# A change to a kernel

A Trainium2 kernel in raw Bass. Each change is traced through the code before it is run; then its result is given, and at the end why.

## The inputs

From the reference program:

~~~python
kernel_name = 'mk_prb_d1_jaxref_r4_77c99b'
_drawn_inputs = setup_inputs
def setup_inputs(seed: int=0):
    np.random.seed(seed)
    _w = jnp.asarray
    def _L0_attn_setup():
        import jax, jax.numpy as jnp
        import numpy as np
        B, N, D = (2, 512, 256)
        H, WS = (16, 128)
        DH = D // H
        HALF = WS // 2
        key = jax.random.key(seed)
        ks = jax.random.split(key, 5)
        return {'x': jax.random.normal(ks[0], (B, N, D), dtype=jnp.float32), 'Wqkv': jax.random.normal(ks[1], (D, 3 * D), dtype=jnp.float32) * 0.02, 'bqkv': jax.random.normal(ks[2], (3 * D,), dtype=jnp.float32) * 0.02, 'Wout': jax.random.normal(ks[3], (D, D), dtype=jnp.float32) * 0.02, 'bout': jax.random.normal(ks[4], (D,), dtype=jnp.float32) * 0.02}
    _L0_attn_in = _L0_attn_setup()
    def _L0_ffn_setup():
        import jax, jax.numpy as jnp
        import numpy as np
        NEG_INF = -1e+30
        def _moe_forward(x, router_w, router_b, w1, b1, w2, b2, top_k=2):
            B, S, D = x.shape
            E = router_w.shape[1]
            logits = jnp.einsum('bsd,de->bse', x, router_w) + router_b
            top_vals, top_idx = jax.lax.top_k(logits, top_k)
            keep = jax.nn.one_hot(top_idx, E, dtype=logits.dtype).sum(-2) > 0
            sparse_logits = jnp.where(keep, logits, NEG_INF)
            gating = jax.nn.softmax(sparse_logits, axis=-1)
            xf = x.reshape(-1, D)
            gf = gating.reshape(-1, E)
            h = jax.nn.relu(jnp.einsum('td,edh->eth', xf, w1) + b1[:, None, :])
            y = jnp.einsum('eth,ehd->etd', h, w2) + b2[:, None, :]
            out = jnp.einsum('etd,te->td', y, gf)
            return out.reshape(B, S, D)
        key = jax.random.key(seed)
        ks = jax.random.split(key, 5)
        B, S, D, E, H = (2, 512, 256, 8, 1024)
        scale = 0.02
        return {'x': jax.random.normal(ks[0], (B, S, D), dtype=jnp.float32), 'router_w': jax.random.normal(ks[1], (D, E), dtype=jnp.float32) * scale, 'router_b': jnp.zeros((E,), dtype=jnp.float32), 'w1': jax.random.normal(ks[2], (E, D, H), dtype=jnp.float32) * scale, 'b1': jnp.zeros((E, H), dtype=jnp.float32), 'w2': jax.random.normal(ks[3], (E, H, D), dtype=jnp.float32) * scale, 'b2': jnp.zeros((E, D), dtype=jnp.float32)}
    _L0_ffn_in = _L0_ffn_setup()
    _d = {'L0_attn_x': _L0_attn_in['x'], 'L0_attn_Wqkv': _L0_attn_in['Wqkv'], 'L0_attn_bqkv': _L0_attn_in['bqkv'], 'L0_attn_Wout': _L0_attn_in['Wout'], 'L0_attn_bout': _L0_attn_in['bout'], 'L0_ffn_router_w': _L0_ffn_in['router_w'], 'L0_ffn_router_b': _L0_ffn_in['router_b'], 'L0_ffn_w1': _L0_ffn_in['w1'], 'L0_ffn_b1': _L0_ffn_in['b1'], 'L0_ffn_w2': _L0_ffn_in['w2'], 'L0_ffn_b2': _L0_ffn_in['b2']}
    _x0 = _d['L0_attn_x']
    _d['L0_attn_x'] = jax.random.normal(jax.random.fold_in(jax.random.key(seed), 1), (8, 512, 256), dtype=_x0.dtype)
    del _x0
    return _d
def setup_inputs(seed=0):
    import zlib
    import numpy as np
    out = dict(_drawn_inputs(seed))
    spreads = {'L0_ffn_router_b': (0.0, 0.303), 'L0_ffn_b1': (0.0, 0.537), 'L0_ffn_b2': (0.0, 0.1)}
    factors = {'L0_attn_Wqkv': 6.085, 'L0_attn_bqkv': 7.665, 'L0_attn_Wout': 5.009, 'L0_attn_bout': 2.933}
    for name, (base, spread) in spreads.items():
        noise = np.random.default_rng([zlib.crc32(name.encode()), seed]).standard_normal(out[name].shape)
        drawn = base * np.exp(spread * noise) if base else spread * noise
        out[name] = jnp.asarray(drawn.astype(out[name].dtype))
    for name, factor in factors.items():
        out[name] = (out[name] * factor).astype(out[name].dtype)
    return out
~~~

## The kernel

This version passes the check below. Parts that the changes do not touch are left out, as marked.

~~~python
import math
from contextlib import ExitStack
import concourse.bass as bass
from concourse import mybir
from concourse.alu_op_type import AluOpType as ALU
F32 = mybir.dt.float32
F32R = mybir.dt.float32r
I32 = mybir.dt.int32
U32 = mybir.dt.uint32
ACT = mybir.ActivationFunctionType
AX = mybir.AxisListType.X
P = 128
B, N, D = 8, 512, 256
T = B * N
H, DH = 16, 16
HALF = 64
E, F = 8, 1024
DC = D // P
FC = F // P
TB = N // P
NT = T // P
HC = P // DH
# ... lines 23 to 26 left out
SLOTS = STEPS * ROWS
HT = SLOTS // P
EPS = 1e-5
GP = 2
# ... lines 31 to 33 left out
QW = N + HALF
SENT = -(-2 * NT // (B - 2))
LAST_SENT = 2 * NT - SENT * (B - 3)
QK_SPLIT = 4 * 2 * DC * N
SCALE = -DH ** -0.5
FAR = 3.0e38
ds = bass.ds
# ... lines 41 to 45 left out
        self.w1, self.b1_cols, self.w2, self.b2 = (inputs[n] for n in ("w1", "b1_cols", "w2", "b2"))
START = 1
def start(eng, sems):
    for sem in sems:
        eng.sem_inc(sem, START)
def load_stack(sp, g, b, n):
# ... lines 52 to 54 left out
    for h in range(2):
        for at, q, k in ((0, g.hi_rows, g.hi_rows), (1, g.hi_rows, g.lo_rows), (2, g.lo_rows, g.hi_rows)):
            rows = slice(h * HALF + at * DH, h * HALF + (at + 1) * DH)
# ... lines 58 to 63 left out
def norm_project(nc, g):
    with ExitStack() as ctx:
        def sb(name, shape, dt=F32):
            return ctx.enter_context(nc.sbuf_tensor(name, shape, dt))
        by = {"sp": [], "pool": [], "v": [], "act": [], "pe": []}
        def sem(name, engine):
            by[engine].append(ctx.enter_context(nc.semaphore(name)))
            return by[engine][-1]
        ps = ctx.enter_context(nc.psum_tensor("ps_project", [P, 8, 512], F32))
# ... lines 73 to 116 left out
        s_qkstore = g.s_qkstore
# ... lines 118 to 120 left out
        bank_t, bank_qk, bank_v = (0, 1), (2, 3), 4
        qk_hi = g.pool[:, 0:2 * 2 * DC * N].rearrange("p (r m n) -> p r m n", r=2, m=2 * DC)
        qk_lo = g.pool[:, 2 * 2 * DC * N:4 * 2 * DC * N].rearrange("p (r m n) -> p r m n", r=2, m=2 * DC)
        x_rows = g.x.rearrange("b (t p) d -> b p t d", p=P)
# ... lines 125 to 136 left out
        with nc.Block() as block:
            @block.sync
            def _(sp):
# ... lines 140 to 159 left out
                def batch(b, par):
                    for half in range(2):
                        m = slice(half * DC, (half + 1) * DC)
                        sp.wait_ge(s_qklo, 4 * b + DC * half + DC + QK0)
                        sp.sem_inc(g.tick, 1)
                        for split, of in ((g.hi_dram, qk_hi), (g.lo_dram, qk_lo)):
                            sp.dma_start(split[ds(b, 1), m].rearrange("b m p n -> (b p) m n"),
                                         of[:, par, m]).then_inc(s_qkstore[par], 16)
                        if half == 0 and more(b, 1):
                            sp.wait_ge(s_xn, b + 2 + START)
                            sp.sem_inc(g.tick, 1)
                            if more(b, 3):
                                sp.wait_ge(s_x, 16 * b + 48 + START)
                                sp.sem_inc(g.tick, 1)
                                load(b + 3, 1 - par)
                            sp.wait_ge(s_xnout, 16 * b + 16 + START)
                            sp.sem_inc(g.tick, 1)
                            store_xn(b + 1, 1 - par)
# ... lines 178 to 232 left out
            def _(v):
# ... lines 234 to 282 left out
                def batch(b, par):
                    for m in range(2 * DC):
                        if m == DC + 1 and more(b, 1):
                            lo_of_tokens(b + 1, 1 - par)
                        v.wait_ge(s_qkhi, 4 * b + m + 1 + START)
                        v.scalar_tensor_tensor(out=qk_lo[:, par, m].bitcast(F32R), in0=ps[:, bank_qk[m % 2], :],
                                               scalar=b_s[:, m:m + 1], in1=qk_hi[:, par, m],
                                               op0=ALU.add, op1=ALU.subtract).then_inc(s_qklo, 1)
                        if m == 0 and more(b, 1):
                            inverse_root(b + 1)
                        if m == 1 and more(b, 2):
                            statistics(b + 2, par)
                        if m >= DC:
                            n = m - DC
                            v.wait_ge(s_vhi, 2 * b + n + 1 + START)
                            v.tensor_tensor(g.v_of(b, 1, 2 * n).bitcast(F32R), v_tiles(n),
                                            g.v_of(b, 0, 2 * n), ALU.subtract).then_inc(s_vlo, 1)
                    lg_ps = ps[:, bank_v:bank_v + TB, D:D + 2 * E]
                    v.tensor_tensor(lg[:], lg_ps[:, :, E:2 * E],
                                    rb[:].unsqueeze(1).to_broadcast([P, TB, E]), ALU.add
                                    ).then_inc(s_lglo, 1)
                    v.wait_ge(s_lglo, b + 1 + START)
                    v.tensor_tensor(g.logits[:, ds(b * TB, TB), :], lg_ps[:, :, 0:E], lg[:], ALU.add
                                    ).then_inc(s_lgout, 1)
                each_batch(v, batch)
                v.wait_ge(s_lgout, B + START)
            @block.scalar
            def _(act):
# ... lines 311 to 314 left out
                def hi_of_tokens(b, ring):
                    for c in range(DC):
                        act.wait_ge(s_tr, 2 * b + c + 1 + START)
                        act.activation(xt_hi[:, ring, c], ps[:, bank_t[c], :], ACT.Copy).then_inc(s_hi, 1)
                def norm(b, ring, fresh=False):
                    act.wait_ge(s_rstd, b + 1 + START)
                    if not fresh:
                        act.wait_ge(s_tr, 2 * b - 2 + START)
                        act.sem_inc(g.tick, 1)
# ... lines 324 to 338 left out
                def batch(b, par):
                    for m in range(2 * DC):
                        if m == DC + 1 and more(b, 1):
                            hi_of_tokens(b + 1, 1 - par)
                        act.wait_ge(s_qk, 4 * b + m + 1 + START)
                        if m == 0:
                            act.wait_ge(s_qkstore[par], 32 * (b - par) + START)
                            act.sem_inc(g.tick, 1)
                        act.activation(qk_hi[:, par, m].bitcast(F32R), ps[:, bank_qk[m % 2], :], ACT.Identity,
                                       bias=b_s[:, m:m + 1]).then_inc(s_qkhi, 1)
                        if m == 0 and more(b, 1):
                            variance_root(b + 1)
                        if m == 1 and more(b, 1):
                            norm(b + 1, 1 - par)
                        if m >= DC:
                            n = m - DC
                            act.wait_ge(s_v, 2 * b + n + 1 + START)
                            act.activation(g.v_of(b, 0, 2 * n).bitcast(F32R), v_tiles(n), ACT.Copy).then_inc(s_vhi, 1)
                each_batch(act, batch)
            @block.tensor
            def _(pe):
# ... lines 360 to 370 left out
                def values(b, hi, lo, t):
                    n = 0
                    for c in range(DC):
                        for xx, w, end in ((hi, w_hi, WIDE), (hi, w_lo, 3 * D), (lo, w_hi, WIDE)):
                            ins = pe.matmul(ps[:, bank_v + t, 0:end - 2 * D], xx[:, c, t * P:(t + 1) * P],
                                            w[:, c, 2 * D:end], start=(n == 0), stop=(n == 5),
                                            skip_group_check=True)
# ... lines 378 to 380 left out
                def batch(b, par):
                    hi, lo = xt_hi[:, par], xt_lo[:, par]
                    pe.wait_ge(s_lo, 2 * b + 2 + START)
                    pe.sem_inc(g.tick, 1)
                    for m in range(2 * DC):
                        pe.wait_ge(s_qklo, 4 * b + m - 1 + QK0)
                        n = 0
                        for c in range(DC):
                            for w, xx in ((w_hi, hi), (w_hi, lo), (w_lo, hi)):
                                ins = pe.matmul(ps[:, bank_qk[m % 2], :], w[:, c, m * P:(m + 1) * P],
                                                xx[:, c, :], start=(n == 0), stop=(n == 5))
                                n += 1
                        ins.then_inc(s_qk, 1)
                        if m == 1:
                            pe.wait_ge(s_vlo, 2 * b + START)
                            pe.sem_inc(g.tick, 1)
                            pe.wait_ge(s_lgout, b + START)
                        if m in (1, 2):
                            values(b, hi, lo, m - 1)
                        if m == 2 and more(b, 1):
                            transpose_tokens(b + 1, 1 - par)
                    values(b, hi, lo, 2)
                    values(b, hi, lo, 3)
                each_batch(pe, batch)
def attend(nc, g):
    with ExitStack() as ctx:
        def sb(name, shape, dt=F32):
            return ctx.enter_context(nc.sbuf_tensor(name, shape, dt))
        by = {"sp": [], "pool": [], "v": [], "act": [], "pe": []}
        def sem(name, engine):
            by[engine].append(ctx.enter_context(nc.semaphore(name)))
            return by[engine][-1]
# ... lines 413 to 415 left out
        ps = ctx.enter_context(nc.psum_tensor("ps_attend", [P, 8, 512], F32))
        wo_hi = sb("wo_hi", [P, DC, D], F32R)
        wo_lo = sb("wo_lo", [P, DC, D], F32R)
        b_o = sb("b_o", [P, D])
# ... lines 420 to 434 left out
        part = sb("part", [P, 2, 2, NT])
        expert_f = sb("expert_f", [P, STEPS])
        pick, rest, tied, both = g.pick, g.rest, g.tied, g.both
        in_tile, count, through, earlier, placed, passed = (
            g.in_tile, g.count, g.through, g.earlier, g.placed, g.passed)
# ... lines 440 to 443 left out
        xb = sb("xb", [P, TB, D])
        low = sb("low", [P, WT, TB])
        total = sb("total", [P, DC, TB, HC])
        inv_s = sb("inv_s", [P, TB, HC])
        inv = sb("inv", [P, TB, HC, DH])
        inv_t = sb("inv_t", [P, N])
        pt = sb("pt", [P, 2, 2, SPAN], F32R)
        a_hi = sb("a_hi", [P, DC, N], F32R)
        a_lo = sb("a_lo", [P, DC, N], F32R)
        entry = sb("entry_b", [P, SENT, 2])
        entry_at = sb("entry_at_b", [P, SENT], U32)
# ... lines 455 to 462 stand in the diff
        s_top = sem("s_top", "v")
        s_pick = sem("s_pick", "v")
        s_gap = sem("s_gap", "v")
        s_ratio = sem("s_ratio", "act")
# ... lines 467 to 469 left out
        s_vm = sem("s_vm", "pool")
# ... lines 471 to 478 left out
        s_invt = sem("s_invt", "pe")
        s_inv = sem("s_inv", "pool")
        s_invs = sem("s_invs", "act")
        s_a = sem("s_a", "v")
# ... lines 483 to 490 stand in the diff
        bank_s, bank_t, bank_o, bank_m = ((0, 1), (2, 3)), (4, 5), 6, 7
        heads = DC * HC
        x_rows = g.x.rearrange("b (t p) d -> b p t d", p=P)
        out_rows = g.out.rearrange("b (t p) d -> b p t d", p=P)
        def at_tile(i):
            return slice(W * i, W * i + (P if i == TB - 1 else W))
        def each_batch(eng, batch):
            batch(0, True, False)
            with eng.Fori(1, B - 1) as b:
                batch(b, False, False)
            batch(B - 1, False, True)
        with nc.Block() as block:
            @block.sync
            def _(sp):
                start(sp, by["sp"])
                sp.dma_start(wo_raw, g.Wout.rearrange("(c p) n -> p c n", p=P)).then_inc(s_in, 16)
                sp.dma_start(b_o[:], g.bout.partition_broadcast(P)).then_inc(s_in, 16)
                sp.dma_start(b_v[:], g.bqkv[2 * D:3 * D].rearrange("(c p) -> p c", p=P),
                             allow_slow_non_contiguous=True).then_inc(s_in, 16)
                def next_stack(b, n):
# ... lines 511 to 558 stand in the diff
                start(pool, by["pool"])
                def copy_entries(b, sent):
                    tiles = ds((b - 2) * SENT, sent)
                    pool.tensor_copy(entry[:, 0:sent], g.entry[:].rearrange("p t k w -> p (t k) w")[:, tiles, :]
                                     ).then_inc(s_entry, 1)
# ... lines 564 to 566 left out
                    pool.sem_inc(g.tick, 1)
                def send(at):
                    pool.indirect_dma_start(
                        g.table_dram, bass.IndirectOffsetOnAxis(ap=entry_at[:, at:at + 1], axis=0),
                        entry[:, at, :], None, bounds_check=SLOTS - 1, oob_is_err=False).then_inc(s_sent, 16)
                def repeat_inverse(u):
# ... lines 573 to 583 stand in the diff
                    pool.sem_inc(g.tick, 1)
                    pool.tensor_tensor(a_lo[:, c], inv_t[:], a_hi[:, c].bitcast(F32), ALU.subtract).then_inc(s_alo, 1)
                def batch(b, first, last):
                    second = isinstance(b, int) and b == 1
                    for n in range(heads):
                        m, j, ring = heads * b + n, n % HC, n % 2
                        if not (first and n < 2):
                            pool.wait_ge(s_pv, m - 1 + START)
                            pool.sem_inc(g.tick, 1)
                        old = DH * ((j - 2) % HC)
                        pool.memset(v_m[:, ring, :, :, old:old + DH].rearrange("p h t d -> p (h t) d").bitcast(F32), 0.0)
                        pool.tensor_copy(v_m[:, ring, :, :, DH * j:DH * (j + 1)].rearrange("p h t d -> p (h t) d"),
                                         g.v_chunk(b, n // HC)[:, :, DH * j:DH * (j + 1)]
# ... lines 597 to 604 stand in the diff
                            sent = LAST_SENT if last else SENT
                            if n == 2:
                                copy_entries(b, sent)
                            if 2 <= n < 2 + sent:
                                send(n - 2)
# ... lines 610 to 630 stand in the diff
                def mask(b, k, half, fresh=False):
                    m, ring = heads * b + k, k % WT
                    if half == 0:
                        v.wait_ge(s_s, m + 1 + START)
                        if not fresh:
                            v.wait_ge(s_t, 2 * (m - WT + 1) + START)
                            v.sem_inc(g.tick, 1)
                    for i in (2 * half, 2 * half + 1):
                        cols = at_tile(i)
                        bank = bank_s[k % 2][i // 2]
                        ins = v.tensor_tensor_reduce(
                            out=wt[:, ring, cols], in0=ps[:, bank, cols.start % 512:(cols.stop - 1) % 512 + 1],
                            in1=edge[:] if i == TB - 1 else band[:], scale=1.0, scalar=FAR, op0=ALU.add, op1=ALU.min,
# ... lines 644 to 646 left out
                def lo_of_weights(b, k, h):
                    m, (hi, lo) = heads * b + k, (pt[:, k % 2, 0], pt[:, k % 2, 1])
                    f, l = h * 512, min(SPAN, h * 512 + 512)
                    v.wait_ge(s_phi, 2 * m + h + 1 + START)
                    v.tensor_tensor(lo[:, f:l], ps[:, bank_t[h], 0:l - f], hi[:, f:l].bitcast(F32),
                                    ALU.subtract).then_inc(s_plo, 1)
                def invert(b, c, fresh):
                    u = 2 * b + c
                    v.wait_ge(s_exp, heads * b + HC * (c + 1) + START)
                    if not fresh:
                        v.wait_ge(s_inv, u + START)
                    v.reciprocal(inv_s[:], total[:, c]).then_inc(s_rec, 1)
                def normalise(u):
                    v.wait_ge(s_pv, HC * (u + 1) + START)
# ... lines 661 to 667 stand in the diff
                def per_tile(a):
                    return a.unsqueeze(2).to_broadcast([P, NT, E])
                order = g.expert_rank.unsqueeze(1).to_broadcast([P, NT, E])
                def find_top(n, part):
                    left = g.logits if n == 0 else rest
                    if part == 0:
# ... lines 674 to 676 left out
                    elif part == 1:
# ... lines 678 to 681 left out
                    else:
# ... lines 683 to 685 left out
                        if n == 0:
                            v.scalar_tensor_tensor(out=rest, in0=pick[:, 0], scalar=-FAR, in1=left,
                                                   op0=ALU.mult, op1=ALU.add).then_inc(s_top, 1)
                            v.wait_ge(s_top, 6 + START)
                        else:
                            v.tensor_tensor(ratio[:], top[:, 1, :], top[:, 0, :], ALU.subtract).then_inc(s_gap, 1)
                            v.tensor_tensor(both, pick[:, 0], pick[:, 1], ALU.add).then_inc(s_pick, 1)
# ... lines 693 to 719 left out
                def place_tokens():
                    v.wait_ge(s_rank, 8 + START)
                    v.tensor_tensor(earlier, in_tile, through.rearrange("p e t -> p t e"), ALU.add).then_inc(s_rank, 1)
# ... lines 723 to 729 left out
                    v.tensor_reduce(slot[:].rearrange("p k t -> p (k t)"), placed.rearrange("p k t e -> p (k t) e"),
                                    AX, ALU.add).then_inc(s_rank, 1)
                def write_entries():
# ... lines 733 to 738 left out
                    v.tensor_copy(part[:], part_i[:]).then_inc(s_rank, 1)
# ... lines 740 to 743 left out
                    v.tensor_scalar(denom[:], ratio[:], 1.0, None, ALU.add).then_inc(s_rank, 1)
# ... lines 745 to 751 left out
                def name_steps():
# ... lines 753 to 756 left out
                    v.tensor_reduce(expert_f[:], passed, AX, ALU.add).then_inc(s_rank, 1)
                    v.wait_ge(s_rank, 19 + START)
                    v.tensor_scalar(g.step_expert[:], expert_f[:], float(E - 1), None, ALU.min)
                for k in range(WT - 1):
                    for half in range(2):
                        mask(0, k, half, True)
                def batch(b, first, last):
                    second = isinstance(b, int) and b == 1
                    for n in range(heads):
                        if n % HC == HC - 1:
# ... lines 767 to 774 stand in the diff
                        if first and n == 14:
                            count_tokens()
                        if second and n == 3:
                            place_experts()
                        if second and n == 5:
                            place_tokens()
                        if second and n == 11:
                            write_entries()
                        if second and n == 13:
                            name_steps()
                        for half in range(2):
                            lo_of_weights(b, n, half)
                            if not (last and n + 3 >= heads):
                                mask(b, n + 3, half, first and n == 0)
                        if first and n == 3:
                            v.wait_ge(s_wohi, 1 + START)
                            v.tensor_tensor(wo_lo[:], wo_raw, wo_hi[:].bitcast(F32), ALU.subtract
                                            ).then_inc(s_wolo, 1)
                            v.wait_ge(s_bias, 1 + START)
                            v.tensor_tensor(b_o[:], b_o[:], ps[:, bank_m, 0:D], ALU.add).then_inc(s_bo, 1)
                batch(0, True, False)
                batch(1, False, False)
                with v.Fori(2, B - 1) as b:
                    batch(b, False, False)
                batch(B - 1, False, True)
                normalise(2 * B - 1)
                add_projected(B - 1, 0)
                add_projected(B - 1, 1, bank_t[0])
            @block.scalar
            def _(act):
                start(act, by["act"])
                def exponentials(b, k, half):
                    m, c, j, ring = heads * b + k, k // HC % DC, k % HC, k % WT
                    if j == 0 and half == 0 and k:
                        act.wait_ge(s_rec, 2 * b + k // HC - 1 + START)
                    act.wait_ge(s_low, 2 * m + half + 1 + START)
                    for i in (2 * half, 2 * half + 1):
# ... lines 812 to 814 left out
                    if half:
                        ins.then_inc(s_exp, 1)
                def hi_of_weights(b, k, fresh):
                    m = heads * b + k
                    if not fresh:
                        act.wait_ge(s_pv, m - 1 + START)
                    for h in range(2):
                        act.wait_ge(s_t, 2 * m + h + 1 + START)
                        f, l = h * 512, min(SPAN, h * 512 + 512)
                        act.activation(pt[:, k % 2, 0, f:l], ps[:, bank_t[h], 0:l - f], ACT.Copy).then_inc(s_phi, 1)
                def inverse_out(u, fresh):
                    act.wait_ge(s_invt, u + 1 + START)
                    if not fresh:
                        act.wait_ge(s_alo, u + START)
                    act.activation(inv_t[:, HALF:N], ps[:, bank_m, 0:N - HALF], ACT.Copy)
                    act.activation(inv_t[:, 0:HALF], ps[:, bank_m, N - HALF:N], ACT.Copy).then_inc(s_invs, 1)
# ... lines 831 to 833 left out
                def batch(b, first, last):
                    for n in range(heads):
                        hi_of_weights(b, n, first and n < 2)
                        if not (last and n + 1 >= heads):
                            exponentials(b, n + 1, 1)
                        if n % HC == 0 and not (first and n == 0):
                            inverse_out(2 * b + n // HC - 1, first and n == HC)
                        if first and n == 13:
                            act.wait_ge(s_gap, 1 + START)
                            act.activation(ratio[:], ratio[:], ACT.Exp).then_inc(s_ratio, 1)
                        if first and n == 2:
                            act.wait_ge(s_in, 48 + START)
                            act.activation(wo_hi[:], wo_raw, ACT.Copy).then_inc(s_wohi, 1)
                        if not (last and n + 2 >= heads):
                            exponentials(b, n + 2, 0)
# ... lines 849 to 851 left out
            def _(pe):
                start(pe, by["pe"])
                def scores(b, k, fresh=False):
# ... lines 855 to 860 left out
                    at = (2 * GP * (group % 2) + 2 * a + h) * QW
# ... lines 862 to 880 left out
                def weighted_values(b, k):
                    m, j, ring = heads * b + k, k % HC, k % 2
                    pe.wait_ge(s_vm, m + 1 + START)
                    pe.wait_ge(s_plo, 2 * m + 2 + START)
                    if j == 0:
                        pe.wait_ge(s_a, 2 * b + k // HC + START)
                    hi, lo = pt[:, ring, 0], pt[:, ring, 1]
                    for t, (a, z, o) in enumerate(((3 * HALF, 3 * P, 0), (3 * P, 5 * P, HALF),
                                                   (5 * P, 7 * P, 3 * HALF), (0, 3 * HALF, 5 * HALF))):
                        for p, (vv, w) in enumerate(((0, hi), (0, lo), (1, hi))):
                            rows = P if j == 0 and p == 0 else max(80, DH * (j + 1))
                            ins = pe.matmul(ps[0:rows, bank_o, o:o + z - a], v_m[:, ring, vv, t, 0:rows], w[:, a:z],
                                            start=(j == 0 and t == 0 and p == 0),
                                            stop=(j == HC - 1 and t == TB - 1 and p == 2),
                                            skip_group_check=True)
                    ins.then_inc(s_pv, 1)
                def transpose_inverse(u):
                    pe.wait_ge(s_inv, u + 1 + START)
                    for i in range(TB):
# ... lines 900 to 919 stand in the diff
                scores(0, 2)
                def batch(b, first, last):
# ... lines 922 to 938 stand in the diff
                                ins = pe.matmul(ps[:, bank_m, 0:D], b_v[:, c:c + 1].to_broadcast([P, P]),
                                                wo_raw[:, c, :], start=(c == 0), stop=(c == DC - 1))
                            ins.then_inc(s_bias, 1)
                        if first and n == 13:
                            sel = both.rearrange("p t e -> p (t e)")
                            pe.wait_ge(s_pick, 1 + START)
                            pe.wait_ge(s_invs, 1 + START)
                            pe.matmul(ps[:, bank_m, 0:NT * E], g.before, sel, start=True, stop=True).then_inc(s_count, 1)
                            pe.matmul(ps[:, bank_m, NT * E:2 * NT * E], g.ones, sel, start=True, stop=True,
                                      skip_group_check=True).then_inc(s_count, 1)
                each_batch(pe, batch)
                transpose_inverse(2 * B - 1)
                weighted_values(B - 1, heads - 1)
                project(B - 1, 0)
                project(B - 1, 1, bank=bank_t[0])
def experts(nc, g):
    with ExitStack() as ctx:
        def sb(name, shape, dt=F32):
            return ctx.enter_context(nc.sbuf_tensor(name, shape, dt))
        by = {"sp": [], "pool": [], "v": [], "act": [], "pe": []}
        def sem(name, engine):
            by[engine].append(ctx.enter_context(nc.semaphore(name)))
            return by[engine][-1]
        def dma_sem(name):
            return ctx.enter_context(nc.semaphore(name))
        ps = ctx.enter_context(nc.psum_tensor("ps_experts", [P, 8, 512], F32))
        w1_hi = sb("w1_hi", [P, DC, F], F32R)
        w1_lo = sb("w1_lo", [P, DC, F], F32R)
        w2_hi = sb("w2_hi", [P, FC, D], F32R)
        w2_lo = sb("w2_lo", [P, FC, D], F32R)
        b1 = sb("b1_s", [P, E * FC])
# ... lines 970 to 1004 left out
        bank_h, bank_t, bank_y = (0, 1, 2, 3), 4, (5, 6)
# ... lines 1006 to 1009 left out
        with nc.Block() as block:
            @block.sync
            def _(sp):
# ... lines 1013 to 1017 left out
                sp.dma_start(g.w1_of(E - 1), g.w1[E - 1].rearrange("(c p) f -> p c f", p=P)).then_inc(s_last, 16)
                sp.dma_start(g.w2_of(E - 1), g.w2[E - 1].rearrange("(m p) d -> p m d", p=P)).then_inc(s_last, 16)
# ... lines 1020 to 1022 left out
            def _(pool):
                start(pool, by["pool"])
                def gather(s, row_step, ring):
                    pool.tensor_copy(index[:, ring], g.rows[:, ds(2 * row_step, 2), 0].bitcast(U32)).then_inc(s_idx, 1)
                    pool.wait_ge(s_idx, s + 1 + START)
                    pool.sem_inc(g.tick, 1)
# ... lines 1029 to 1038 left out
                with pool.Fori(0, STEPS // RING) as trip:
                    for turn in range(RING):
                        s = RING * trip + turn
                        pool.tensor_copy(target[:], g.rows[:, ds(2 * s, 2), 0].bitcast(U32)).then_inc(s_target, 1)
                        pool.wait_ge(s_target, s + 1 + START)
                        pool.sem_inc(g.tick, 1)
                        pool.wait_ge(s_y, s + 1 + START)
                        pool.sem_inc(g.tick, 1)
# ... lines 1047 to 1051 left out
                        for h in range(2):
                            pool.wait_ge(s_g[h], 16 * s + 48)
                            pool.sem_inc(g.tick, 1)
                        pool.wait_ge(s_tr, s + 1 + START)
                        pool.sem_inc(g.tick, 1)
                        gather(s + 3, (s + 3) % STEPS, turn)
                        for h in range(2):
                            pool.wait_ge(s_sum[h], 16 * s + 16)
                            pool.sem_inc(s_summed if h else g.tick, 1)
# ... lines 1061 to 1063 left out
            def _(v):
# ... lines 1065 to 1088 left out
                first = expert_of(v, 0)
# ... lines 1090 to 1093 left out
                with v.Fori(0, STEPS // RING) as trip:
                    for turn in range(RING):
# ... lines 1096 to 1103 left out
                        v.sem_inc(g.tick, 1)
# ... lines 1105 to 1111 left out
                        v.sem_inc(g.tick, 1)
# ... lines 1113 to 1118 left out
            def _(act):
                start(act, by["act"])
                def hi_of_w1(e, n):
                    cols = slice(n * FG, (n + 1) * FG)
                    act.activation(w1_hi[:, :, cols], g.w1_of(e)[:, :, cols], ACT.Copy).then_inc(s_w1hi, 1)
                def hi_of_w2(e, n):
                    m = slice(n * MG, (n + 1) * MG)
                    act.activation(w2_hi[:, m], g.w2_of(e)[:, m], ACT.Copy).then_inc(s_w2hi, 1)
                def hi_of_rows(s):
                    act.wait_ge(s_tr, s + 1 + START)
                    act.sem_inc(g.tick, 1)
                    act.activation(xt_hi[:].rearrange("p c n -> p (c n)"), ps[:, bank_t, :], ACT.Copy
                                   ).then_inc(s_xhi, 1)
                def hidden(s, e, n):
                    act.wait_ge(s_l1, 4 * s + n + 1 + START)
                    act.sem_inc(g.tick, 1)
                    act.wait_ge(s_h, (4 * s + n - 1 if n > 1 else 4 * s) + START)
                    act.sem_inc(g.tick, 1)
# ... lines 1137 to 1140 left out
                def gated_bias(s, e):
                    act.wait_ge(s_b2, 16 + START)
                    act.wait_ge(s_y, s + START)
                    act.sem_inc(g.tick, 1)
# ... lines 1145 to 1148 left out
                first = expert_of(act, 0)
# ... lines 1150 to 1215 left out
def build(nc, g):
    with ExitStack() as ctx:
        def sb(name, shape, dt=F32):
            return ctx.enter_context(nc.sbuf_tensor(name, shape, dt))
# ... lines 1220 to 1222 left out
        g.table_dram = nc.dram_tensor("table", (SLOTS, 2), F32).ap()
# ... lines 1224 to 1231 left out
        at = QK_SPLIT
        def carve(*shape, dt=F32):
            nonlocal at
            size = math.prod(shape)
# ... lines 1236 to 1243 left out
        g.late, g.ones, g.before = carve(P), carve(P), carve(P)
# ... lines 1245 to 1248 left out
        g.rest, g.tied, g.both = g.placed[:, 0], g.placed[:, 1], carve(NT, E)
        g.in_tile, g.earlier = carve(NT, E), carve(NT, E)
        g.count, g.through = carve(E, NT), carve(E, NT)
# ... lines 1252 to 1254 left out
        g.rows = sb("rows", [P, HT, 2])
# ... lines 1256 to 1262 left out
        def w1_of(e):
            return g.pool[:, ds(e * per_expert, DC * F)].rearrange("p (c f) -> p c f", c=DC)
        def w2_of(e):
            return g.pool[:, ds(e * per_expert + DC * F, FC * D)].rearrange("p (m d) -> p m d", m=FC)
        g.v_of, g.v_chunk, g.w1_of, g.w2_of = v_of, v_chunk, w1_of, w2_of
        g.tick = ctx.enter_context(nc.semaphore("tick"))
        g.s_qkstore = [ctx.enter_context(nc.semaphore(f"s_qkstore{par}")) for par in range(2)]
# ... lines 1270 to 1288 left out
def kernel(**inputs):
# ... lines 1290 to 1293 left out
    g = Shared({
        name: nc.dram_tensor(f"in_{name}", a.shape, mybir.dt.from_np(a.dtype), kind="ExternalInput").ap()
# ... lines 1296 to 1300 left out
~~~

## The check

Each version is built for the chip and then run in the instruction-level simulator with its race detector on. The run must end, and the outputs must be finite and agree with the reference within bounds. A version can fail by a data race, a semaphore race, a deadlock, NaN or inf, wrong values, a read of memory that it has not written, or a refusal by the build. The simulator fills memory that was never written with NaN and refuses most reads of bytes that still belong to an earlier tile. The race detector takes semaphore waits and drains, with what follows from them, as order. Queue order serves between TensorE's matmuls and transposes, except in the row-tile case below; on another engine it does not order a compute instruction's write after an earlier compute instruction's read, whatever the distance. It also counts as data races, when nothing orders them, two engines on one PSUM bank and 32-partition quadrant, reads included; two matmuls from different row tiles of one tiling mode into one bank and quadrant; and two Pool instructions in which different Q7 cores both read or both write the same 16 partitions, the cores being counted from each operand's start partition. A wait on an engine's compute instruction covers its earlier compute instructions. Most reads of SBUF or PSUM bytes last written under another tensor's name are refused, padding included.

## Change 1, to the kernel above

~~~diff
--- before.py
+++ after.py
@@ -455,8 +455,8 @@
         s_in = sem("s_in", "sp")
         s_wohi = sem("s_wohi", "act")
         s_wolo = sem("s_wolo", "v")
-        s_xb = sem("s_xb", "sp")
-        s_out = sem("s_out", "sp")
+        s_xb = [sem("s_xb0", "sp"), sem("s_xb1", "sp")]
+        s_out = [sem("s_out0", "sp"), sem("s_out1", "sp")]
         s_wload = sem("s_wload", "sp")
         s_bias = sem("s_bias", "pe")
         s_bo = sem("s_bo", "v")
@@ -483,8 +483,9 @@
         s_ahi = sem("s_ahi", "pool")
         s_alo = sem("s_alo", "pool")
         s_proj = sem("s_proj", "pe")
+        s_proj0 = sem("s_proj0", "pe")
         s_done = sem("s_done", "v")
-        s_biased = sem("s_biased", "pool")
+        s_biased = [sem("s_biased0", "pool"), sem("s_biased1", "pool")]
         s_entry = sem("s_entry", "pool")
         s_rows = sem("s_rows", "sp")
         s_sent = ctx.enter_context(nc.semaphore("s_sent"))
@@ -511,48 +512,79 @@
                     sp.wait_ge(s_s, heads * b + 2 * GP * (n - 1) + START)
                     sp.sem_inc(g.tick, 1)
                     load_stack(sp, g, b, n)
-                def batch(b, first, last=False):
+                def tokens(b, h):
+                    return slice(2 * h, 2 * h + 2), ds(b, 1)
+                def load_tokens(b, h):
+                    t, at = tokens(b, h)
+                    sp.dma_start(xb[:, t], x_rows[at, :, t].rearrange("b p t d -> (b p) t d")).then_inc(s_xb[h], 16)
+                def store_out(b, h):
+                    t, at = tokens(b, h)
+                    sp.wait_ge(s_done, 2 * b + h + 1 + START)
+                    sp.sem_inc(g.tick, 1)
+                    sp.dma_start(out_rows[at, :, t].rearrange("b p t d -> (b p) t d"), xb[:, t]).then_inc(s_out[h], 16)
+                def stored(b, h):
+                    sp.wait_ge(s_out[h], 16 * b + 16 + START)
+                    sp.sem_inc(g.tick, 1)
+                def load_w1(e):
+                    sp.wait_ge(s_wload, 32 * e + START)
+                    sp.sem_inc(g.tick, 1)
+                    sp.dma_start(g.w1_of(e), g.w1[ds(e, 1)].rearrange("e (c p) f -> (e p) c f", p=P)
+                                 ).then_inc(s_wload, 16)
+                def load_w2(e):
+                    sp.dma_start(g.w2_of(e), g.w2[ds(e, 1)].rearrange("e (m p) d -> (e p) m d", p=P)
+                                 ).then_inc(s_wload, 16)
+                def batch(b, second):
                     next_stack(b, 2)
+                    if not second:
+                        stored(b - 2, 1)
+                    load_tokens(b - 1, 1)
+                    load_w1(b - 1)
                     next_stack(b, 3)
-                    if not first:
-                        sp.wait_ge(s_done, 2 * b + START)
-                        sp.sem_inc(g.tick, 1)
-                        sp.dma_start(out_rows[ds(b - 1, 1)].rearrange("b p t d -> (b p) t d"), xb[:]
-                                     ).then_inc(s_out, 16)
-                    if not last:
-                        next_stack(b, 4)
-                    if not first:
-                        sp.wait_ge(s_out, 16 * b + START)
-                        sp.sem_inc(g.tick, 1)
-                    sp.dma_start(xb[:], x_rows[ds(b, 1)].rearrange("b p t d -> (b p) t d")).then_inc(s_xb, 16)
-                    if not first:
-                        sp.wait_ge(s_wload, 32 * b - 32 + START)
-                        sp.sem_inc(g.tick, 1)
-                        sp.dma_start(g.w1_of(b - 1), g.w1[ds(b - 1, 1)].rearrange("e (c p) f -> (e p) c f", p=P)
+                    store_out(b - 1, 0)
+                    next_stack(b, 4)
+                    stored(b - 1, 0)
+                    load_tokens(b, 0)
+                    load_w2(b - 1)
+                    next_stack(b, 5)
+                    store_out(b - 1, 1)
+                def first_batch():
+                    next_stack(0, 2)
+                    next_stack(0, 3)
+                    load_tokens(0, 0)
+                    for par in range(2):
+                        sp.wait_ge(g.s_qkstore[par], 32 * B + START)
+                    next_stack(0, 4)
+                    next_stack(0, 5)
+                def last_batch(b):
+                    next_stack(b, 2)
+                    stored(b - 2, 1)
+                    load_tokens(b - 1, 1)
+                    load_w1(b - 1)
+                    next_stack(b, 3)
+                    for h in range(2):
+                        store_out(b - 1, h)
+                    for h in range(2):
+                        stored(b - 1, h)
+                        load_tokens(b, h)
+                    sp.wait_ge(s_sent, 16 * 2 * NT)
+                    sp.dma_start(g.rows[:], g.table_dram.rearrange("(p h) w -> p h w", p=P)
+                                 ).then_inc(s_rows, 16)
+                    for half in range(2):
+                        m = slice(half * FC // 2, (half + 1) * FC // 2)
+                        sp.wait_ge(s_vm, heads * b + HC * (half + 1) + START)
+                        sp.dma_start(g.w2_of(b - 1)[:, m],
+                                     g.w2[ds(b - 1, 1)].rearrange("e (m p) d -> (e p) m d", p=P)[:, m]
                                      ).then_inc(s_wload, 16)
-                    if last:
-                        sp.wait_ge(s_sent, 16 * 2 * NT)
-                        sp.dma_start(g.rows[:], g.table_dram.rearrange("(p h) w -> p h w", p=P)
-                                     ).then_inc(s_rows, 16)
-                        for half in range(2):
-                            m = slice(half * FC // 2, (half + 1) * FC // 2)
-                            sp.wait_ge(s_vm, heads * b + HC * (half + 1) + START)
-                            sp.dma_start(g.w2_of(b - 1)[:, m],
-                                         g.w2[ds(b - 1, 1)].rearrange("e (m p) d -> (e p) m d", p=P)[:, m]
-                                         ).then_inc(s_wload, 16)
-                        sp.wait_ge(s_done, 2 * b + 2 + START)
-                        sp.dma_start(out_rows[ds(b, 1)].rearrange("b p t d -> (b p) t d"), xb[:]).then_inc(s_out, 16)
-                    else:
-                        if not first:
-                            sp.dma_start(g.w2_of(b - 1), g.w2[ds(b - 1, 1)].rearrange("e (m p) d -> (e p) m d", p=P)
-                                         ).then_inc(s_wload, 16)
-                        next_stack(b, 5)
-                batch(0, True)
-                with sp.Fori(1, B - 1) as b:
+                    for h in range(2):
+                        store_out(b, h)
+                first_batch()
+                batch(1, True)
+                with sp.Fori(2, B - 1) as b:
                     batch(b, False)
-                batch(B - 1, False, True)
+                last_batch(B - 1)
                 sp.wait_ge(s_rows, 16 + START)
-                sp.wait_ge(s_out, 16 * B + START)
+                for h in range(2):
+                    sp.wait_ge(s_out[h], 16 * B + START)
                 sp.wait_ge(s_wload, 32 * (E - 1) + 16 + START)
             @block.gpsimd
             def _(pool):
@@ -573,11 +605,23 @@
                     pool.wait_ge(s_rec, u + 1 + START)
                     pool.sem_inc(g.tick, 1)
                     pool.tensor_copy(inv[:], inv_s[:].unsqueeze(3).to_broadcast([P, TB, HC, DH])).then_inc(s_inv, 1)
-                def split_output(u, c, fresh):
+                def add_bias(b, h, n):
+                    if n == 0:
+                        pool.wait_ge(s_xb[h], 16 * b + 16 + START)
+                        pool.sem_inc(g.tick, 1)
+                    t = 2 * h + n
+                    ins = pool.tensor_tensor(xb[:, t], xb[:, t], b_o[:], ALU.add)
+                    if n == 1:
+                        ins.then_inc(s_biased[h], 1)
+                def split_output(b, c, fresh):
+                    u = 2 * b + c
                     pool.wait_ge(s_a, u + 1 + START)
                     pool.sem_inc(g.tick, 1)
                     if not fresh:
-                        pool.wait_ge(s_proj, u - c + START)
+                        if c == 0:
+                            pool.wait_ge(s_proj0, b + START)
+                        else:
+                            pool.wait_ge(s_proj, 2 * b + START)
                         pool.sem_inc(g.tick, 1)
                     pool.tensor_copy(a_hi[:, c], inv_t[:]).then_inc(s_ahi, 1)
                     pool.wait_ge(s_ahi, u + 1 + START)
@@ -597,8 +641,10 @@
                                          ).then_inc(s_vm, 1)
                         if j == HC - 1:
                             repeat_inverse(2 * b + n // HC)
-                        if j == 1 and not (first and n == 1):
-                            split_output(2 * b + n // HC - 1, (n // HC - 1) % DC, first)
+                        if n == 1 and not first:
+                            split_output(b - 1, 1, second)
+                        if n == HC + 5:
+                            split_output(b, 0, first)
                         if second and n == heads - 1:
                             pool.wait_ge(s_placed, 1 + START)
                         if not first and not second:
@@ -610,21 +656,20 @@
                             if n == heads - 2 and not last:
                                 pool.wait_ge(s_sent, 16 * SENT * (b - 1))
                                 pool.sem_inc(g.tick, 1)
-                        if n == heads - 3:
-                            if first:
+                        if n in (4, 5) and not first:
+                            add_bias(b - 1, 1, n - 4)
+                        if n in (14, 15):
+                            if first and n == 14:
                                 pool.wait_ge(s_bo, 1 + START)
-                            pool.wait_ge(s_xb, 16 * b + 16 + START)
-                            pool.sem_inc(g.tick, 1)
-                        for t in {heads - 3: (0,), heads - 2: (1, 2), heads - 1: (3,)}.get(n, ()):
-                            ins = pool.tensor_tensor(xb[:, t], xb[:, t], b_o[:], ALU.add)
-                        if n == heads - 1:
-                            ins.then_inc(s_biased, 1)
+                            add_bias(b, 0, n - 14)
+                            if last:
+                                add_bias(b, 1, n - 14)
                 batch(0, True, False)
                 batch(1, False, False)
                 with pool.Fori(2, B - 1) as b:
                     batch(b, False, False)
                 batch(B - 1, False, True)
-                split_output(2 * B - 1, DC - 1, False)
+                split_output(B - 1, 1, False)
             @block.vector
             def _(v):
                 start(v, by["v"])
@@ -661,7 +706,7 @@
                     v.wait_ge(s_invs, u + 1 + START)
                     v.tensor_tensor(inv_t[:], ps[:, bank_o, :], inv_t[:], ALU.mult).then_inc(s_a, 1)
                 def add_projected(b, h, bank=bank_m):
-                    v.wait_ge(s_biased, b + 1 + START)
+                    v.wait_ge(s_biased[h], b + 1 + START)
                     v.wait_ge(s_proj, 2 * b + h + 1 + START)
                     v.tensor_tensor(xb[:, 2 * h:2 * h + 2], ps[:, bank, :].rearrange("p (t d) -> p t d", d=D),
                                     xb[:, 2 * h:2 * h + 2], ALU.add).then_inc(s_done, 1)
@@ -767,8 +812,8 @@
                             invert(b, n // HC, first and n == HC - 1)
                         if n % HC == 1 and not (first and n == 1):
                             normalise(2 * b + n // HC - 1)
-                        if n in (5, 8) and not first:
-                            add_projected(b - 1, (n - 5) // 3)
+                        if n in ((5, 8) if last else (7, 15)) and not first:
+                            add_projected(b - 1, (n - 7) // 8 if not last else (n - 5) // 3)
                         if first and n in (3, 4, 5, 6, 11, 12):
                             k = (3, 4, 5, 6, 11, 12).index(n)
                             find_top(k // 3, k % 3)
@@ -900,20 +945,28 @@
                         ins = pe.transpose(ps[:, bank_m, i * P:(i + 1) * P],
                                            inv[:, i].rearrange("p h d -> p (h d)"), g.ident[:])
                     ins.then_inc(s_invt, 1)
-                def project(b, h, part=None, bank=bank_m):
-                    pe.wait_ge(s_wolo, 1 + START)
-                    pe.wait_ge(s_alo, 2 * b + 2 + START)
-                    if bank == bank_m:
-                        pe.wait_ge(s_done, 2 * b + h + START)
-                    products = [(t, c, a, w) for t in range(2) for c in range(DC)
+                def project(b, h, piece=0, pieces=1, bank=bank_m):
+                    products = [(c, t, a, w) for c in range(DC) for t in range(2)
                                 for a, w in ((a_hi, wo_hi), (a_lo, wo_hi), (a_hi, wo_lo))]
-                    third = len(products) // 3
-                    for k, (t, c, a, w) in enumerate(products):
-                        if part is None or k // third == part:
-                            tok = (2 * h + t) * P
-                            ins = pe.matmul(ps[:, bank, t * D:(t + 1) * D], a[:, c, tok:tok + P], w[:, c, :],
-                                            start=(k % 6 == 0), stop=(k % 6 == 5), skip_group_check=True)
-                    if part in (None, 2):
+                    size = len(products) // pieces
+                    here = range(piece * size, (piece + 1) * size)
+                    for k in here:
+                        c, t, a, w = products[k]
+                        if k % 6 == 0 or k == here[0]:
+                            pe.wait_ge(s_alo, 2 * b + c + 1 + START)
+                            pe.sem_inc(g.tick, 1)
+                        if k == 0:
+                            pe.wait_ge(s_wolo, 1 + START)
+                            if bank == bank_m:
+                                pe.wait_ge(s_done, 2 * b + h + START)
+                                pe.sem_inc(g.tick, 1)
+                        tok = (2 * h + t) * P
+                        ins = pe.matmul(ps[:, bank, t * D:(t + 1) * D], a[:, c, tok:tok + P], w[:, c, :],
+                                        start=(k % 6 % 3 == 0 and c == 0), stop=(k % 3 == 2 and c == DC - 1),
+                                        skip_group_check=True)
+                        if h and k == len(products) // 2 - 1:
+                            ins.then_inc(s_proj0, 1)
+                    if piece == pieces - 1:
                         ins.then_inc(s_proj, 1)
                 scores(0, 0, True)
                 scores(0, 1, True)
@@ -922,17 +975,24 @@
                     for n in range(heads):
                         after_first = not (first and n == 0)
                         transposes(b, n, not after_first)
-                        if n == HC and not first:
-                            pe.wait_ge(s_done, 2 * b + START)
-                            pe.sem_inc(g.tick, 1)
                         if n % HC == 0 and after_first:
+                            if not first:
+                                pe.wait_ge(s_done, (2 * b - 2 if n == 0 else 2 * b if last else 2 * b - 1) + START)
+                                pe.sem_inc(g.tick, 1)
                             transpose_inverse(2 * b + n // HC - 1)
                         if not (last and n + 3 >= heads):
                             scores(b, n + 3)
                         if after_first:
                             weighted_values(b, n - 1)
-                        if 2 <= n <= 7 and not first:
-                            project(b - 1, (n - 2) // 3, (n - 2) % 3)
+                        if last and 2 <= n <= 7:
+                            if n == 2:
+                                pe.wait_ge(s_invs, 2 * b + START)
+                            project(b - 1, (n - 2) // 3, (n - 2) % 3, 3)
+                        if not first and not last and n % HC in (1, 2, 3, 4, 5, 6):
+                            if n % HC == 1:
+                                pe.wait_ge(s_invs, 2 * b + n // HC + START)
+                                pe.sem_inc(g.tick, 1)
+                            project(b - 1, n // HC, n % HC - 1, 6)
                         if first and n == 1:
                             pe.wait_ge(s_in, 48 + START)
                             for c in range(DC):
~~~

### Trace

1. Hunks in order.
- Semaphores: `s_xb`, `s_out` and `s_biased` become pairs, one per half of `xb`. `s_proj0` is new, owned by pe.
- sp: `xb` is loaded and stored in halves. The w1 and w2 loads move apart, batches 0, 1 and 7 are unrolled, and a wait on `g.s_qkstore[par]` is added.
- pool: `add_bias` works per half. `split_output(b, c, fresh)` moves to n = 1 (c = 1) and n = 13 (c = 0) and waits on `s_proj0` or `s_proj`.
- v: `add_projected` waits on `s_biased[h]` and runs at n = 7, 15 (5, 8 in the last batch).
- pe `project`: products are reordered with c outermost, in 6 or 3 pieces, with new `start` and `stop`, into `bank_m` (bank 7).
- pe batch: new `s_done` and `s_invs` waits, and new positions for the pieces.

2. PSUM groups in `project`. The new list is `[(c, t, a, w) for c in range(DC) for t in range(2) for a, w in ...]`, 12 products. The output is `ps[:, bank, t * D:(t + 1) * D]`: t = 0 takes columns 0:256 and t = 1 takes 256:512 of one 512-column bank, on all 128 partitions. The flag is `start=(k % 6 % 3 == 0 and c == 0)`.
- k = 0: c0 t0, start set.
- k = 1, 2: c0 t0, accumulate.
- k = 3: c0 t1, 3 % 6 % 3 = 0, start set.
- k = 4, 5: c0 t1, accumulate.
- k = 6: c1 t0, start clear.
- k = 7, 8: c1 t0. k = 9 to 11: c1 t1.

Does the start at k = 3 disturb the t = 0 group, which is still open? The Trainium skill, "PSUM — Partial Sum Buffer", states that a first matmul clears the written-bits of the whole 2 KiB bank on the quadrants it writes. A later matmul without the flag overwrites where the bit is clear, with no error raised. After k = 3 only columns 256:512 have bits set. At k = 6 the write to columns 0:256 therefore overwrites the c = 0 partial sum. The t = 0 tile ends with chunk c = 1 alone, while t = 1 is complete. `skip_group_check=True` stays on the call. The old order finished t = 0 (k = 0 to 5) before the start at k = 6. Token tiles 0 and 2 of every batch lose half of the contraction, giving finite wrong values on every schedule.

3. Other writers of bank 7 between pieces. In a middle batch `transpose_inverse` runs at n = 0 and 8, and the pieces at n = 1 to 6 (h = 0) and 9 to 14 (h = 1), so they do not interleave.
- Against act's read in `inverse_out`: at n = 1 pe waits `s_invs >= 2b + START`, the count after u = 2b − 1. At n = 9 it waits 2b + 1, the count after u = 2b. For b = 1 these are 2 and 3, both met by act at n = 0 and 8.
- Against v's read: at n = 0 pe waits `s_done` 2b − 2, which is `add_projected(b-2, 1)`. At n = 8 it waits 2b − 1, which is (b−1, 0) at v's n = 7. The last batch waits 14, which is (6, 1) at v's n = 8, needing `s_proj` 14 from pe's n = 7.
- In the last batch `project(6, 1)` at n = 5 waits `s_done` 13, given at v's n = 5 after `s_proj` 13 at pe's n = 4. Ahead of that, v's `lo_of_weights(7, 4)` and `mask(7, 7)` need nothing of pe later than `scores(7, 7)` at n = 4, which precedes the piece of `project`, so no cycle forms.
- The count matmuls of batch 0 (n = 13) are read by v at n = 14. `transpose_inverse(1)` waits `s_inv` 2, from pool after `s_rec` 2, from v at n = 15. That wait covers v's earlier read.

4. `a_hi` and `a_lo`. `split_output(b, 0)` at pool n = 13 overwrites chunk 0, read by `project(b-1, 1)` at k = 0 to 5. It waits `s_proj0 >= b + START`. The increment sits on k = 5 when h = 1, once per projected batch, so the count is b after batch b−1. With 6 pieces k = 5 is piece 2, at pe's n = 11. With 3 pieces it is in piece 1, and k = 11 carries `s_proj`, so no instruction increments both.
- `split_output(b-1, 1)` waits `s_proj >= 2(b-1)`, the end of `project(b-2, 1)`. For the tail call with b = 7 the value is 14, which is met.
- Readers wait `s_alo >= 2b + c + 1`. For `project(0, 0)`, 1 comes from batch 0 n = 13 and 2 from batch 1 n = 1.

5. Can the later split at n = 13 deadlock? `inverse_out(2b+1)` waits `s_alo` 2b + 1 at the next batch's n = 0, which is after n = 13. pe at n = 11 needs `s_vm` for head 10, which pool issues before n = 13. pool at n = 13 first waits `s_pv` for head 11, given at pe's n = 12, already past `s_proj0`. `inv_t` is read by the split and rewritten by act only after the `s_alo` wait. This chain holds.

6. `xb` halves, with b = 2.
- Half 1: `stored(0, 1)` waits `s_out[1]` 16, then `load_tokens(1, 1)` makes `s_xb[1]` 32. `add_bias(1, 1, 0)` waits 32. v waits `s_biased[1]` 2, and `store_out(1, 1)` waits `s_done` 4.
- Half 0: `store_out(1, 0)` waits `s_done` 3, `stored(1, 0)` waits 32, `load_tokens(2, 0)` gives 48, and pool waits 48 at n = 14.
- Each DMA semaphore has one transfer in flight, since every load follows the store of the same half. Final counts are 128 on each `s_out[h]`.
- In the last batch pool's n = 14 waits `s_xb[1]` 128, which follows `s_done` 14 at v's n = 8.
- `s_biased[h]` sits on the second add, and a wait on it covers the first. `b_o` is covered by `s_bo` at batch 0 n = 14.

7. sp order against the stacks. `next_stack(b, n)` waits `s_s >= 16b + 4(n−1)`. pe issues `scores(b, n+3)`, so `next_stack(b, 4)` needs head 11, issued at pe's n = 8. `store_out(b-1, 0)` precedes it and needs v's n = 7, whose `s_proj` comes at pe's n = 6. `store_out(b-1, 1)` needs v's n = 15 and follows `next_stack(b, 5)`. pool's n = 4 waits on `load_tokens(b-1, 1)`, which follows `s_s` 16b + 4 (pe's n = 0). The stack waits inside `scores` are left out.

8. `s_wload` and the weight region. `load_w1(e)` waits 32e, the total of all transfers issued before it: 0, 32, up to 192. The end count is 192 + 16 + 32 = 240, matching `32 * (E - 1) + 16`. `load_w1` now runs earlier in the batch. `g.w1_of(e)` shares `g.pool` with `qk_hi`, `qk_lo`, `wo_raw` and the values. The layout lines and `per_expert` are left out.

9. The new `s_qkstore[par]` wait is for `32 * B + START` = 257. Each batch issues 2 halves × 2 DMAs × 16 = 64 to its parity, and four batches give 256. act's passing wait `32 * (b - par)` agrees: 64 at b = 2. The lines of `load_stack` and the `START` increment of these semaphores are left out.

10. Weighing. The printed waits close every race and cycle tested in steps 3 to 9. The earlier w1 load in step 8 rests on unseen layout lines and remains only a possibility. The flag fault in step 2 is certain on every schedule. It leaves finite data, with chunk 0 of the output projection missing from half the tokens. The run is expected to end with values outside the bounds.

Verdict before the run: it gives wrong values (chance of passing: 3 in 100).

### Result

The version failed with a data race.

~~~text
PsumBankConflict: PSUM bank conflict (core 0): Activation READ(ps_attend) and the earlier PE WRITE(ps_attend) both use PSUM bank 7, partitions 0-31, and nothing orders them: the earlier instruction is PE instruction #3762 and engine Activation is only synchronized with PE instructions through #3744.
Prior Instruction I-5881 :  PE Matmult out=[dt.float32@ps_attend_set+3840:[[4096, 128], [1, 256]]] in=[dt.float32r@wo_lo_set:[[512, 128], [1, 256]], dt.float32r@a_hi_set+128:[[1024, 128], [1, 128]]] start_tensor_calc=False stop_tensor_calc=False tile_size=(128, 128) tile_position=(0, 0) 
Current Instruction I-4040 : ACT Activation wait:S[s_alo]>=16 out=[dt.float32@inv_t_set+64:[[512, 128], [1, 448]]] in=[dt.float32@ps_attend_set+3584:[[4096, 128], [1, 448]], 0, 1, 0] func=ActivationFunctionType.Copy 
~~~

## Trying a fix

PE wrote columns 256:512 of bank 7 (`ps_attend_set+3840`) from `a_hi` chunk 0, token 128: k = 5 of the tail `project(B - 1, 0)`. ACT waits `s_alo>=16`, so it is `inverse_out(15)`, reading the result of `transpose_inverse(2 * B - 1)`. The old project waited for both splits; the second follows `s_a`, hence `s_invs` and ACT's read. The new per-chunk `pe.wait_ge(s_alo, 2 * b + c + 1 + START)` lets chunk 0 start after the n = 13 split. Step 3 checked only batches. This repair orders the tail project in `bank_m` after `s_invs` 2B; the calls inside batches already wait, and the call in `bank_t[0]` is covered by `s_plo`. Separately, step 2's start at k = 3 clears tile 0's written-bits, so only k = 0 may start.

~~~diff
--- before.py
+++ after.py
@@ -963,5 +963,5 @@
                         tok = (2 * h + t) * P
                         ins = pe.matmul(ps[:, bank, t * D:(t + 1) * D], a[:, c, tok:tok + P], w[:, c, :],
-                                        start=(k % 6 % 3 == 0 and c == 0), stop=(k % 3 == 2 and c == DC - 1),
+                                        start=(k == 0), stop=(k % 3 == 2 and c == DC - 1),
                                         skip_group_check=True)
                         if h and k == len(products) // 2 - 1:
@@ -1010,4 +1010,6 @@
                 transpose_inverse(2 * B - 1)
                 weighted_values(B - 1, heads - 1)
+                pe.wait_ge(s_invs, 2 * B + START)
+                pe.sem_inc(g.tick, 1)
                 project(B - 1, 0)
                 project(B - 1, 1, bank=bank_t[0])
~~~

`s_invs` reaches 2B + START after ACT's last read, which needs `s_invt` from the preceding transposes and the split at n = 13, so no cycle forms. With the start at k = 0 alone, k = 3 finds clear bits and overwrites, and k = 6 and 9 accumulate; `weighted_values` uses the same idiom. No other writer enters bank 7 between pieces. The first run reached the tail, which leaves chiefly errors visible only in final values or later phases. Chance of passing: 88 in 100.

The patched version passed the check.

The run confirms the tail race's cure and values within bounds; the patched version was not run on a chip. The new `s_invs` wait was never tried with the old start flag, so no run shows the need of `start=(k == 0)`; it rests on step 2. That no other writer enters bank 7 between pieces rests in part on lines of `scores` and `transposes` that are left out. The patch cures: the tail's chunk-0 products give up their overlap with ACT's last read of bank 7, and the earlier chunk-0 start in the batches stays. A wait inside `project`, under `if bank == bank_m`, is another place.

## Why change 1 failed

The deciding rule is the check's own: two engines on one bank and quadrant must be ordered, reads included. The Trainium skill, "PSUM — Partial Sum Buffer", agrees: on a chip an overlap raises a collision error, and an early matmul overwrites the inverses (not run). Before the change, `pe.wait_ge(s_alo, 2 * b + 2 + START)` stood ahead of every product and carried ACT's read through `normalise` and the second split.

The trace in hindsight. No step visited pe's tail after `each_batch(pe, batch)`. Step 3, "Other writers of bank 7 between pieces", checked ACT's read only at the calls inside the batches, which carry new `s_invs` waits.

Step 4 noted "Readers wait `s_alo >= 2b + c + 1`" and ran it only for `project(0, 0)`, as a guard of `a_hi` and `a_lo` alone. Step 1 never listed the drop from `2 * b + 2`. With b = 7, c = 0 the count is 15, not 16. The printed `normalise(2 * B - 1)` waits `s_invs` 16, so ACT must still read bank 7 after `transpose_inverse(15)`.

The flag fault of step 2 follows from the skill page, but no run showed it: the patched version mends both at once. Step 10's "The run is expected to end" was false: the race was reported first, and wrong values show only in the finished outputs.

To carry over. When a change lowers the count of a wait at the head of a helper that writes a PSUM bank, list every read or write of that bank by another engine that the old count ordered, directly or through other engines, and see that a wait still orders each. Rerun each call site with numbers, including the calls after the loop.
